# A change to a kernel

A Trainium2 kernel in Tile for eight cores. Each change is traced through the code before it is run; then its result is given, and at the end why.

## The inputs

From the reference program:

~~~python
kernel_name = 'mk_vit_tower_d1_tok_img256_r4_f80869'
~~~

The reference program's inputs, by name, type and shape, before any split over the cores:

~~~text
x: bfloat16 [16, 1, 224, 224]
L0_tok_W: bfloat16 [64, 64]
L0_tok_b: bfloat16 [64]
L0_attn_W_ih: bfloat16 [64, 64]
L0_attn_W_hh: bfloat16 [64, 64]
L0_attn_b_ih: bfloat16 [64]
L0_attn_b_hh: bfloat16 [64]
L0_ffn_gate_w: bfloat16 [64, 16]
L0_ffn_gate_b: bfloat16 [16]
L0_ffn_w1: bfloat16 [16, 64, 128]
L0_ffn_b1: bfloat16 [16, 128]
L0_ffn_w2: bfloat16 [16, 128, 64]
L0_ffn_b2: bfloat16 [16, 64]
L0_ffn_gamma: bfloat16 [64]
L0_ffn_beta: bfloat16 [64]
~~~

## The kernel

This version passes the check below. Lines that stand in the diff are not repeated here, as marked.

~~~python
from contextlib import ExitStack
import ml_dtypes
import numpy as np
import concourse.bass as bass
from concourse import mybir
F32 = mybir.dt.float32
BF16 = mybir.dt.bfloat16
F16 = mybir.dt.float16
ACTF = mybir.ActivationFunctionType
ALU = mybir.AluOpType
PSUM = bass.MemoryType.PSUM
T, E = 16, 16
CH = [(0, 4), (4, 4), (8, 4), (12, 4)]
EPS = 1e-5
def input_shard_spec():
    return {"x": (None, None, ("core_a", "core_b"), "hbm")}
def _constants():
    q = np.zeros((64, 64), np.float64)
    for m in range(63):
        q[m, : m + 1] = 1.0
        q[m, m + 1] = -(m + 1)
        q[m] /= np.sqrt((m + 1) * (m + 2))
    qt = q.T
    c = np.zeros((128, 6, 128), np.float64)
    c[:64, 0, :64] = qt
    c[:64, 0, 64:] = qt
    c[64, 0, 63] = 1.0
    c[64, 0, 127] = 1.0
    c[:, 1, :] = np.eye(128)
    for j in range(2):
        s = slice(64 * j, 64 * j + 64)
        c[64 * j : 64 * j + 63, 2, j] = 1.0 / 64
        c[64 * j : 64 * j + 64, 2, 2 + j] = 1.0 / 64
        c[s, 3, s] = qt
        c[s, 4, s] = q
        c[s, 5, :64] = np.eye(64)
        c[s, 5, 64:] = np.eye(64)
    return c.reshape(128, 768).astype(np.float16)
def _selectors():
    c = np.zeros((68, 17, 128), np.float16)
    for j in range(2):
        for e in range(17):
# ... lines 43 to 48 stand in the diff
def _body(tc, ins, outs):
# ... lines 50 to 64 stand in the diff
        ps = ctx.enter_context(tc.tile_pool(name="ps", bufs=1, space=PSUM))
        dp = ctx.enter_context(tc.tile_pool(name="dp", bufs=1, space=bass.MemoryType.DRAM))
# ... lines 67 to 73 stand in the diff
            PE.matmul(o, lhsT=lhsT, rhs=rhs, start=True, stop=True)
        xin = sb([112, 8, 112], BF16, "xin")
        identb = sb([128, 128], BF16, "identb")
        cstA = sb([128, 3, 128], F16, "cstA")
        cstB = sb([128, 3, 128], F16, "cstB")
        sel = sb([68, 17, 128], F16, "sel")
        W = sb([64, 2, 64], BF16, "W")
        Wih = sb([64, 64], BF16, "Wih")
        Whh = sb([64, 2, 64], BF16, "Whh")
        bcol = sb([65, 1], BF16, "bcol")
        bhc = sb([128, 1], BF16, "bhc")
        boc = sb([128, 1], BF16, "boc")
        gamb = sb([128, 1], BF16, "gamb")
        w1r = sb([65, 16, 128], BF16, "w1r")
        gwr = sb([64, 16], BF16, "gwr")
        gbr = sb([98, 16], BF16, "gbr")
        w2r = sb([128, 16, 64], BF16, "w2r")
        b2r = sb([128, 2, 64], BF16, "b2r")
        def two(name):
            return ins[name][:, :].unsqueeze(1).broadcast_to([64, 2, 64])
        def col(name):
            return ins[name][:].unsqueeze(1)
        dum = sb([1, 2], F32, "dum")
        nhalf = sb([98, 4], F32, "nhalf")
        WqB = sb([128, 128], F16, "WqB")
        WTB = sb([128, 128], BF16, "WTB")
        WhhB = sb([128, 128], BF16, "WhhB")
        WihB = sb([128, 128], F16, "WihB")
        gqB = sb([128, 32], F16, "gqB")
        GG = [sb([98, 2, 128], F16, f"GG{k}") for k in range(2)]
        c3 = cdram[:, :].rearrange("p (s c) -> p s c", s=6)
        SP.dma_start(out=xin[:], in_=ins["x"][:, 0].rearrange("t (i p) w -> (t i) p w", p=8))
        ACT.dma_start(out=cstA[:], in_=c3[:, 0:3])
        DVE.memset(dum[:, 0:1], 0.0)
        ACT.activation(out=dum[:, 1:2], in_=dum[:, 0:1], func=ACTF.Tanh)
        SP.dma_start(out=W[:], in_=two("L0_tok_W"))
        for t_ in (WqB, WihB, WhhB, WTB, gqB, b2r):
            DVE.memset(t_[:], 0.0)
        DVE.memset(bcol[64:65, :], 1.0)
        POOL.dma_start(out=bcol[0:64, :], in_=col("L0_tok_b"))
        SP.dma_start(out=Wih[:], in_=ins["L0_attn_W_ih"][:, :])
        SP.dma_start(out=Whh[:], in_=two("L0_attn_W_hh"))
        POOL.dma_start(out=bhc[0:64, :], in_=col("L0_attn_b_ih"))
        POOL.dma_start(out=bhc[64:128, :], in_=col("L0_attn_b_hh"))
        SP.dma_start(out=w1r[0:64], in_=ins["L0_ffn_w1"].rearrange("e h f -> h e f"))
        SP.dma_start(out=w1r[64:65], in_=ins["L0_ffn_b1"][:, :].unsqueeze(0))
        SP.dma_start(out=cstB[:], in_=c3[:, 3:6])
        SP.dma_start(out=w2r[:], in_=ins["L0_ffn_w2"].rearrange("e f h -> f e h"))
        SP.dma_start(out=gwr[:], in_=ins["L0_ffn_gate_w"][:, :])
        SP.dma_start(out=gbr[:], in_=ins["L0_ffn_gate_b"][:].unsqueeze(0).broadcast_to([98, 16]))
        SP.dma_start(out=sel[:], in_=sdram[:, :].rearrange("p (s c) -> p s c", s=17))
        SP.dma_start(out=b2r[34:50, 0, :], in_=ins["L0_ffn_b2"][:, :])
        SP.dma_start(out=b2r[51:67, 1, :], in_=ins["L0_ffn_b2"][:, :])
        for j in (0, 64):
            SP.dma_start(out=gamb[j : j + 64, :], in_=col("L0_ffn_gamma"))
        SP.dma_start(out=boc[0:64, :], in_=col("L0_ffn_beta"))
        SP.dma_start(out=boc[64:128, :], in_=col("L0_tok_b"))
        SP.dma_start(out=identb[:], in_=idram[:, :])
        POOL.memset(nhalf[:], -0.5)
        for k in range(2):
            POOL.memset(GG[k][:], 0.0)
            POOL.memset(GG[k][:, :, 50:51], 1.0)
            POOL.memset(GG[k][:, :, 67:68], 1.0)
        C1, IDH = cstA[:, 0, :], cstA[:, 1, :]
        V12, V3 = cstA[:, 2, 0:2], cstA[:, 2, 2:4]
# ... lines 139 to 198 stand in the diff
        def eps_add(v_ps, n, name):
            vs = wk.tile([98, 2 * n], F32, name=f"vs{name}", tag=f"vs{n}")
            DVE.tensor_scalar(out=vs[:], in0=v_ps, scalar1=EPS, scalar2=None, op0=ALU.add)
            return vs
        def rsqrt(vs, n, name, dt):
            rs = wk.tile([98, 2 * n], dt, name=f"rs{name}", tag=f"rs{n}{dt}")
            POOL.tensor_tensor(out=rs[:], in0=vs[:], in1=nhalf[:, 0 : 2 * n], op=ALU.pow)
            return rs
        def spread(rs, b_ps, n):
            for k in range(n):
                for j in range(2):
                    mm1(
                        b_ps[64 * j : 64 * j + 64, 98 * k : 98 * k + 98],
                        rs[:, 2 * k + j : 2 * k + j + 1].broadcast_to([98, 64]), IDH[0:98, 0:98],
                    )
        u1 = [sb([128, 196], F16, f"u1_{g}") for g in range(4)]
# ... lines 215 to 320 stand in the diff
        for c, (t0, n) in enumerate(CH):
# ... lines 322 to 396 stand in the diff
                        in0=L["th"][:].rearrange("n (k a) e -> n k a e", a=2)[:, :, a, :],
# ... lines 398 to 417 stand in the diff
                        in_=gdr[c][r0:r1, :].rearrange("e n -> (e n)").unsqueeze(0)
# ... lines 419 to 589 stand in the diff
~~~

## The check

Each version is built for the chip and then run in the instruction-level simulator with its race detector on. The run must end, and the outputs must be finite and agree with the reference within bounds. A version can fail by a data race, a semaphore race, a deadlock, NaN or inf, wrong values, a read of memory that it has not written, or a refusal by the build. The simulator fills memory that was never written with NaN and refuses most reads of bytes that still belong to an earlier tile. Tile gives a tile its slot at its first write; tiles of one tag take their slots in the order in which the code first writes them, while other ready work may be reordered; a deadlock over slots is found when the kernel is built.

## Change 1, to the kernel above

~~~diff
--- before.py
+++ after.py
@@ -43,6 +43,53 @@
             c[17 * j + e, e, 64 * j : 64 * j + 63] = 1.0
             c[34 + 17 * j + e, e, 64 * j + 63] = 1.0
     return c.reshape(68, 17 * 128)
+class Planner:
+    TAIL = dict(PE=0.18, ACT=0.14, DVE=0.13, POOL=0.08, SP=0.0)
+    def __init__(self):
+        self.ops = []
+        self.done = {}
+        self.slots = dict(z=4, m=2, y0=1, y1=1)
+    def ready(self, **at):
+        self.done.update(at)
+    def op(self, name, pri, eng, fn, after="", take=(), give=(), tail=None):
+        self.ops.append((pri, len(self.ops), name, eng, fn, after.split(), take, give, tail))
+    def run(self):
+        todo = sorted(self.ops, key=lambda o: o[:2])
+        free = dict.fromkeys(self.TAIL, 0.0)
+        events = []
+        now, order = 0.0, []
+        while todo:
+            for e in [e for e in events if e[0] <= now]:
+                events.remove(e)
+                for tag in e[1]:
+                    self.slots[tag] += 1
+            started = False
+            for o in todo:
+                pri, _, name, eng, fn, after, take, give, tail = o
+                if any(self.done.get(a, 1e9) > now for a in after):
+                    continue
+                if any(self.slots[t] < take.count(t) for t in take):
+                    continue
+                idle = [e for e in eng if free[e] <= now]
+                if not idle:
+                    continue
+                e = min(idle, key=lambda x: eng[x])
+                for t in take:
+                    self.slots[t] -= 1
+                free[e] = now + eng[e]
+                end = free[e] + (self.TAIL[e] if tail is None else tail)
+                self.done[name] = end
+                if give:
+                    events.append((end, give))
+                todo.remove(o)
+                order.append(o)
+                fn(e)
+                started = True
+                break
+            if not started:
+                later = [t for t in list(free.values()) + list(self.done.values()) + [e[0] for e in events] if t > now]
+                assert later, [o[2] for o in todo][:20]
+                now = min(later)
 def kernel(tc, ins, outs):
     with tc.manual_schedule():
         _body(tc, ins, outs)
@@ -50,15 +97,12 @@
     nc = tc.nc
     out = outs[0]
     PE, ACT, DVE, POOL, SP = nc.tensor, nc.scalar, nc.vector, nc.gpsimd, nc.sync
+    ENG = dict(ACT=ACT, DVE=DVE, POOL=POOL)
     cdram = nc.inline_tensor(_constants(), name="kconst")
     sdram = nc.inline_tensor(_selectors(), name="ksel")
     idram = nc.inline_tensor(np.eye(128).astype(ml_dtypes.bfloat16), name="kident")
-    plan = []
-    def at(t, fn, *a, **k):
-        plan.append((t, len(plan), lambda: fn(*a, **k)))
-    def run():
-        for _, _, fn in sorted(plan, key=lambda p: p[:2]):
-            fn()
+    plan = Planner()
+    op = plan.op
     with ExitStack() as ctx:
         pool = ctx.enter_context(tc.tile_pool(name="sb", bufs=1))
         wk = ctx.enter_context(tc.tile_pool(name="wk", bufs=2))
@@ -67,7 +111,7 @@
         def sb(shape, dt, name):
             return pool.tile(shape, dt, name=name)
         def bank(name, tag, shape=(128, 512), dt=F32):
-            return ps.tile(list(shape), dt, name=name, tag=tag, bufs=4 if tag == "z" else 1)
+            return ps.tile(list(shape), dt, name=name, tag=tag, bufs=dict(z=4, m=2).get(tag, 1))
         def mm(o, lhsT, rhs, start, stop):
             PE.matmul(o, lhsT=lhsT, rhs=rhs, start=start, stop=stop, skip_group_check=True)
         def mm1(o, lhsT, rhs):
@@ -139,60 +183,72 @@
         QTB, QB, DUP = cstB[:, 0, :], cstB[:, 1, :], cstB[:, 2, :]
         Wd = W[:].rearrange("d a k -> d (a k)")
         Whd = Whh[:].rearrange("d a k -> d (a k)")
-        def blk(dst, src, w=64, e1=DVE.tensor_copy, e2=DVE.tensor_copy):
-            e1(out=dst[0:64, 0:w], in_=src[0:64])
-            e2(out=dst[64:128, w : 2 * w], in_=src[64:128])
+        def cp(e, out, in_):
+            (ACT.copy if e == "ACT" else ENG[e].tensor_copy)(out=out, in_=in_)
+        EITHER = lambda n: dict(ACT=0.055 + n / 1200, DVE=0.066 + n / 960)
+        S = {}
+        def blk_ops(name, pri, dst, src, after, w=64, give=()):
+            for j in range(2):
+                op(
+                    f"{name}{j}", pri, EITHER(w),
+                    lambda e, j=j: cp(e, dst[64 * j : 64 * j + 64, w * j : w * j + w], src()[64 * j : 64 * j + 64]),
+                    after + (f" {name}0" if j else ""), give=give if j else (),
+                )
+        plan.ready(
+            xin=2.85, cstA=3.2, W=3.3, bcol=3.2, bhc=4.0, Wih=3.8, Whh=4.4, w1r=6.1, cstB=6.4, w2r=7.9,
+            gwr=8.0, gbr=8.1, sel=9.2, b2r=9.2, gamb=10.2, boc=11.4, identb=11.9,
+        )
         xp = sb([112, 7, 2, 8, 8], BF16, "xp")
         xT = sb([128, T, 7, 7], BF16, "xT")
         ihT = sb([64, 64], BF16, "ihT")
-        S = {}
-        def xp_copy(a, cp):
-            cp(
+        for a in range(2):
+            op(f"xp{a}", 0, dict(DVE=0.185), lambda e, a=a: DVE.tensor_copy(
                 out=xp[:, :, a],
                 in_=xin[:].rearrange("n p (j a q) -> n j a p q", a=2, q=8)[:, :, a],
-            )
-        def wq():
+            ), "xin")
+        def wq(e):
             S["wq"] = bank("wq", "y0")
             mm1(S["wq"][:, 0:64], Wd, C1[0:64, 0:64])
-            blk(WqB, S["wq"][:, 0:64])
+        op("wq", 0, dict(PE=0.054), wq, "W cstA", ["y0"])
+        blk_ops("WqB", 0, WqB, lambda: S["wq"][:, 0:64], "wq", give=["y0"])
         def transposes(h):
             j0, j1 = ((0, 4), (4, 7))[h]
-            S["xt", h] = bank(f"xt{h}", "z", (128, 4, 112))
-            for j in range(j0, j1):
-                mm1(
-                    S["xt", h][:, j - j0, :], xp[:, j].rearrange("n a p q -> n (a p q)"),
-                    IDH[0:112, 0:112],
-                )
-        def xT_copy(h, t0, t1, cp):
+            def fn(e):
+                S["xt", h] = bank(f"xt{h}", "z", (128, 4, 112))
+                for j in range(j0, j1):
+                    mm1(
+                        S["xt", h][:, j - j0, :], xp[:, j].rearrange("n a p q -> n (a p q)"),
+                        IDH[0:112, 0:112],
+                    )
+            op(f"tr{h}", 0, dict(PE=0.094 * (j1 - j0)), fn, "xp0 xp1 cstA", ["z"])
+        def xT_copy(h, t0, t1, eng, pri):
             j0, j1 = ((0, 4), (4, 7))[h]
-            src = S["xt", h][:, 0 : j1 - j0, 7 * t0 : 7 * t1]
-            cp(
-                out=xT[:, t0:t1, :, j0:j1].rearrange("k t i j -> k (t i) j"),
-                in_=src.rearrange("k j n -> k n j"),
+            op(
+                f"xT{h}{t0}", pri, {k: v for k, v in EITHER(7 * (t1 - t0) * (j1 - j0)).items() if k in eng},
+                lambda e: cp(
+                    e, xT[:, t0:t1, :, j0:j1].rearrange("k t i j -> k (t i) j"),
+                    S["xt", h][:, 0 : j1 - j0, 7 * t0 : 7 * t1].rearrange("k j n -> k n j"),
+                ),
+                f"tr{h}" + (f" xT{h}0" if t0 else ""), give=["z"] if t0 else [],
             )
-        def wih_a():
+        for h in range(2):
+            transposes(h)
+            xT_copy(h, 0, 4, ("DVE", "ACT")[h], 0)
+            xT_copy(h, 4, 16, ("DVE", "ACT")[h], 2)
+        def wi(e):
             S["wi"] = bank("wi", "y1")
             mm1(S["wi"][0:64, 0:64], Wih[:], IDH[0:64, 0:64])
-            ACT.copy(out=ihT[:], in_=S["wi"][0:64, 0:64])
-        def wih_b():
-            S["wh"] = bank("wh", "y1")
+            mm1(S["wi"][:, 64:128], Whd, IDH[0:64, 0:64])
+        def wh(e):
+            S["wh"] = bank("wh", "z")
             mm1(S["wh"][:, 0:64], C1[0:64, :], ihT[:])
-            mm1(S["wh"][:, 64:128], Whd, IDH[0:64, 0:64])
-            blk(WihB, S["wh"][:, 0:64])
-            blk(WhhB, S["wh"][:, 64:128])
+        op("wi", 3, dict(PE=0.11), wi, "Wih Whh cstA", ["y1"])
+        op("ihT", 3, EITHER(64), lambda e: cp(e, ihT[:], S["wi"][0:64, 0:64]), "wi")
+        blk_ops("WhhB", 4, WhhB, lambda: S["wi"][:, 64:128], "wi ihT", give=["y1"])
+        op("wh", 3, dict(PE=0.054), wh, "ihT", ["z"])
+        blk_ops("WihB", 3, WihB, lambda: S["wh"][:, 0:64], "wh", give=["z"])
         def xTs(t0, n):
             return xT[:, t0 : t0 + n].rearrange("k t i j -> k (t i j)")
-        at(2.81, xp_copy, 0, DVE.tensor_copy)
-        at(2.82, xp_copy, 1, DVE.tensor_copy)
-        at(2.9, wq)
-        at(3.3, transposes, 0)
-        at(3.6, transposes, 1)
-        at(3.9, xT_copy, 0, 0, 4, DVE.tensor_copy)
-        at(4.1, xT_copy, 1, 0, 4, ACT.copy)
-        at(4.15, xT_copy, 0, 4, 16, DVE.tensor_copy)
-        at(4.3, xT_copy, 1, 4, 16, ACT.copy)
-        at(4.35, wih_a)
-        at(5.5, wih_b)
         def var_mm(sq, var_w, v_ps, n):
             for k in range(n):
                 mm1(v_ps[:, 2 * k : 2 * k + 2], sq[:, 98 * k : 98 * k + 98], var_w)
@@ -215,106 +271,121 @@
         def bias_q(o, n):
             return (o, C1[0:65, :], bcol[:].broadcast_to([65, n]))
         def ln1(g):
-            def h_mm():
+            def h_mm(e):
                 S["h", g] = bank(f"h{g}", "z", (128, 196))
                 mm(*bias_q(S["h", g][:], 196), True, False)
                 mm(S["h", g][:], WqB[:], xTs(4 * g, 4), False, True)
-            def square():
-                S["sq", g] = wk.tile([128, 196], BF16, name=f"sqa{g}", tag="sq")
+            def square(e):
+                S["sq", g] = wk.tile([128, 196], BF16, name=f"sqa{g}", tag=f"sqa{g}", bufs=1)
                 ACT.activation(out=S["sq", g][:], in_=S["h", g][:], func=ACTF.Square)
-            def v1_copy():
+            def v1_copy(e):
                 S["v1", g] = wk.tile([128, 196], F32, name=f"v1_{g}", tag=f"v1_{g}", bufs=1)
-                DVE.tensor_copy(out=S["v1", g][:], in_=S["h", g][:])
-            def var():
+                cp(e, S["v1", g][:], S["h", g][:])
+            def var(e):
                 S["vb", g] = bank(f"vb{g}", "m")
                 var_mm(S["sq", g], V12, S["vb", g][0:98, 0:4], 2)
-            def eps():
+            def eps(e):
                 S["vs", g] = eps_add(S["vb", g][0:98, 0:4], 2, f"a{g}")
-            def pw():
+            def pw(e):
                 S["rs", g] = rsqrt(S["vs", g], 2, f"a{g}", F16)
-            def spr():
+            def spr(e):
                 S["sp", g] = bank(f"sp{g}", "z", (128, 196))
                 spread(S["rs", g], S["sp", g], 2)
-            def mul():
+            def mul(e):
                 DVE.tensor_tensor(out=u1[g][:], in0=S["v1", g][:], in1=S["sp", g][:], op=ALU.mult)
-            def x_part():
-                if g % 2 == 0:
-                    S["rnn", g // 2] = bank(f"rnn{g // 2}", ("r", "y0")[g // 2], (128, 8, 49))
-                    mm(
-                        S["rnn", g // 2][:].rearrange("k t n -> k (t n)"), DUP,
-                        bhc[:].broadcast_to([128, 392]), True, False,
-                    )
+            def x_bias(e):
+                S["rnn", g // 2] = bank(f"rnn{g // 2}", ("m", "y0")[g // 2], (128, 8, 49))
+                mm(
+                    S["rnn", g // 2][:].rearrange("k t n -> k (t n)"), DUP,
+                    bhc[:].broadcast_to([128, 392]), True, False,
+                )
+            def x_part(e):
                 dst = S["rnn", g // 2][:, 4 * (g % 2) : 4 * (g % 2) + 4].rearrange("k t n -> k (t n)")
                 mm(dst, WihB[:], u1[g][:], False, False)
-            at((4.43, 4.65, 5.6, 5.75)[g], h_mm)
-            at((4.78, 5.0, 5.95, 6.3)[g], square)
-            at((5.03, 6.05, 7.5, 7.85)[g], v1_copy)
-            at((5.13, 5.3, 6.3, 6.65)[g], var)
-            at((5.42, 5.6, 6.6, 7.55)[g], eps)
-            at((5.62, 6.61, 7.6, 8.6)[g], pw)
-            at((6.75, 7.72, 8.75, 9.75)[g], spr)
-            at((7.2, 8.2, 9.2, 10.2)[g], mul)
-            at((7.6, 8.6, 9.6, 10.6)[g], x_part)
-        T_R = 7.95
-        SR = 0.5
+            p = (0.5, 5, 8, 10)[g]
+            op(f"h{g}", p, dict(PE=0.33), h_mm, f"bcol WqB1 xT00 xT10" + (" xT04 xT14" if g else ""), ["z"])
+            op(f"sqa{g}", p, dict(ACT=0.214), square, f"h{g}")
+            op(f"v1{g}", p + 0.3, EITHER(196), v1_copy, f"h{g} sqa{g}", give=["z"])
+            op(f"va{g}", p, dict(PE=0.1), var, f"sqa{g}", ["m"])
+            op(f"ea{g}", p, dict(DVE=0.069), eps, f"va{g}", give=["m"])
+            op(f"pa{g}", p, dict(POOL=0.983), pw, f"ea{g}" + (f" pa{g - 1}" if g else ""))
+            op(f"sp{g}", p, dict(PE=0.33), spr, f"pa{g} cstA", ["z"])
+            op(f"u{g}", p, dict(DVE=0.273), mul, f"sp{g} v1{g}", give=["z"])
+            if g % 2 == 0:
+                op(f"xb{g // 2}", p, dict(PE=0.33), x_bias, "bhc cstB " + ("ea0" if g == 0 else "ea3"), (["m"], ["y0"])[g // 2])
+            op(f"x{g}", p, dict(PE=0.163), x_part, f"u{g} WihB1 xb{g // 2}")
         for g in range(4):
             ln1(g)
         R = [sb([128, n, 49], F16, f"R{c}") for c, (t0, n) in enumerate(CH)]
         where = [(c, t - t0) for c, (t0, n) in enumerate(CH) for t in range(t0, t0 + n)]
         def rnn_step(t):
-            dst = S["rnn", t // 8][:, t % 8, :]
+            dst = lambda: S["rnn", t // 8][:, t % 8, :]
+            def step(e):
+                c, tl = where[t - 1]
+                mm(dst(), WhhB[:], R[c][:, tl, :], False, True)
+            def tanh(e):
+                c, tl = where[t]
+                ACT.activation(out=R[c][:, tl, :], in_=dst(), func=ACTF.Tanh)
             if t:
-                c, tl = where[t - 1]
-                mm(dst, WhhB[:], R[c][:, tl, :], False, True)
-            c, tl = where[t]
-            ACT.activation(out=R[c][:, tl, :], in_=dst, func=ACTF.Tanh)
+                op(f"rm{t}", 0, dict(PE=0.041), step, f"r{t - 1} x{t // 4} WhhB1")
+            op(
+                f"r{t}", 0, dict(ACT=0.092), tanh, f"rm{t}" if t else "x0",
+                give=["m"] if t == 7 else ["y0"] if t == 15 else [],
+            )
         for t in range(T):
-            at(T_R + SR * t, rnn_step, t)
+            rnn_step(t)
         w1q = sb([128, 16, 128], F16, "w1q")
         gbf = sb([98, 4, 16], F32, "gbf")
         w2c = sb([128, 16, 64], BF16, "w2c")
+        w2s = sb([128, 16], F32, "w2s")
+        w2m = sb([128, 16], F32, "w2m")
+        b2s = sb([128, 2], F32, "b2s")
+        b2m = sb([128, 2], F32, "b2m")
         b2c = sb([128, 2, 64], F32, "b2c")
         b2h = sb([128, 128], F16, "b2h")
         gamf = sb([128, 1], F32, "gamf")
         def w1_prep(k):
-            p_ = bank(f"w1p{k}", "z")
-            mm1(p_[:], C1[0:65, :], w1r[:, 4 * k : 4 * k + 4, :].rearrange("h e f -> h (e f)"))
-            w1d = w1q[:, 4 * k : 4 * k + 4, :].rearrange("h e f -> h (e f)")
-            if k % 2:
-                DVE.tensor_scalar(out=w1d, in0=p_[:], scalar1=0.5, scalar2=None, op0=ALU.mult)
-            else:
-                ACT.mul(out=w1d, in_=p_[:], mul=0.5)
-        def gq_prep():
-            p_ = bank("gqp", "y1")
-            mm1(p_[:, 0:16], C1[0:64, :], gwr[:])
-            blk(gqB, p_[:, 0:16], 16)
-            POOL.tensor_copy(out=gbf[:], in_=gbr[:].unsqueeze(1).broadcast_to([98, 4, 16]))
-        def center(dst, src, n, name):
-            s_ = sb([128, n], F32, f"cs{name}")
-            DVE.reduce_sum(out=s_[:], in_=src, axis=mybir.AxisListType.X)
-            POOL.tensor_scalar(out=s_[:], in0=s_[:], scalar1=1.0 / 64, scalar2=None, op0=ALU.mult)
-            POOL.tensor_tensor(
-                out=dst, in0=src, in1=s_[:].unsqueeze(2).broadcast_to([128, n, 64]), op=ALU.subtract
-            )
-        def w2_prep():
-            center(w2c[:], w2r[:], 16, "w2")
-        def b2_prep():
-            center(b2c[:], b2r[:], 2, "b2")
-            POOL.tensor_scalar(
-                out=b2h[:], in0=b2c[:].rearrange("k a h -> k (a h)"), scalar1=0.5, scalar2=None,
-                op0=ALU.mult,
-            )
-            POOL.tensor_copy(out=gamf[:], in_=gamb[:])
-        def wt_prep():
-            p_ = bank("wtp", "z")
-            mm1(p_[:, 0:64], Wd, IDH[0:64, 0:64])
-            blk(WTB, p_[:, 0:64])
+            def m_(e):
+                S["w1", k] = bank(f"w1p{k}", "z")
+                mm1(S["w1", k][:], C1[0:65, :], w1r[:, 4 * k : 4 * k + 4, :].rearrange("h e f -> h (e f)"))
+            def c_(e):
+                w1d = w1q[:, 4 * k : 4 * k + 4, :].rearrange("h e f -> h (e f)")
+                if e == "DVE":
+                    DVE.tensor_scalar(out=w1d, in0=S["w1", k][:], scalar1=0.5, scalar2=None, op0=ALU.mult)
+                else:
+                    ACT.mul(out=w1d, in_=S["w1", k][:], mul=0.5)
+            op(f"w1m{k}", 12 + 0.5 * k, dict(PE=0.43), m_, "w1r", ["z"])
+            op(f"w1q{k}", 12 + 0.5 * k, EITHER(512), c_, f"w1m{k}", give=["z"])
         for k in range(4):
-            at((5.95, 6.4, 7.1, 8.1)[k], w1_prep, k)
-        at(8.7, gq_prep)
-        at(11.05, w2_prep)
-        at(13.65, b2_prep)
-        at(14.55, wt_prep)
+            w1_prep(k)
+        def gqm(e):
+            S["gq"] = bank("gqp", "z")
+            mm1(S["gq"][:, 0:16], C1[0:64, :], gwr[:])
+        op("gqm", 9, dict(PE=0.03), gqm, "gwr", ["z"])
+        blk_ops("gqB", 9, gqB, lambda: S["gq"][:, 0:16], "gqm", 16, give=["z"])
+        op("gbf", 9, dict(POOL=0.18), lambda e: POOL.tensor_copy(
+            out=gbf[:], in_=gbr[:].unsqueeze(1).broadcast_to([98, 4, 16])), "gbr")
+        def center(dst, src, s_, m_, a, b, name, pri, after):
+            n = b - a
+            op(f"{name}a", pri, dict(DVE=0.07 + n * 0.067), lambda e: DVE.reduce_sum(
+                out=s_[:, a:b], in_=src[:, a:b], axis=mybir.AxisListType.X), after)
+            op(f"{name}b", pri, dict(POOL=0.2), lambda e: POOL.tensor_scalar(
+                out=m_[:, a:b], in0=s_[:, a:b], scalar1=1.0 / 64, scalar2=None, op0=ALU.mult), f"{name}a")
+            op(f"{name}c", pri, dict(POOL=0.1 + n * 0.115), lambda e: POOL.tensor_tensor(
+                out=dst[:, a:b], in0=src[:, a:b],
+                in1=m_[:, a:b].unsqueeze(2).broadcast_to([128, n, 64]), op=ALU.subtract), f"{name}b")
+        for k in range(4):
+            center(w2c, w2r, w2s, w2m, 4 * k, 4 * k + 4, f"w2{k}", 14 + 0.3 * k, "w2r")
+        center(b2c, b2r, b2s, b2m, 0, 2, "b2", 17, "b2r")
+        op("b2h", 17, dict(POOL=0.49), lambda e: POOL.tensor_scalar(
+            out=b2h[:], in0=b2c[:].rearrange("k a h -> k (a h)"), scalar1=0.5, scalar2=None, op0=ALU.mult),
+            "b2c")
+        op("gamf", 18, dict(POOL=0.12), lambda e: POOL.tensor_copy(out=gamf[:], in_=gamb[:]), "gamb")
+        def wtm(e):
+            S["wt"] = bank("wtp", "z")
+            mm1(S["wt"][:, 0:64], Wd, IDH[0:64, 0:64])
+        op("wtm", 17, dict(PE=0.054), wtm, "r7", ["z"])
+        blk_ops("WTB", 17, WTB, lambda: S["wt"][:, 0:64], "wtm", give=["z"])
         v16 = [sb([128, 49 * n], F16, f"v16_{c}") for c, (t0, n) in enumerate(CH)]
         gT = [sb([128, 49 * n], F16, f"gT{c}") for c, (t0, n) in enumerate(CH)]
         gB, gdr = {}, {}
@@ -322,75 +393,75 @@
             if c:
                 gB[c] = sb([128, 17, 49 * n], F16, f"gB{c}")
                 gdr[c] = dp.tile([68, 49 * n], F16, name=f"gdr{c}")
-        def gate(c, t):
+        def gate(c, p):
             t0, n = CH[c]
             cw, nk = 49 * n, n // 2
             G = 2 * nk
             L = {}
-            EW = DVE if c < 2 else POOL
             gg = GG[c % 2]
             sc = gg[:, 0:nk, 0:34].rearrange("n k (a e) -> n k a e", a=2)
             gp = gg[:, 0:nk, 34:68].rearrange("n k (a e) -> n k a e", a=2)
-            def q_mm():
-                L["q"] = bank(f"q{c}", "y1" if c == 1 else "m")
+            def q_mm(e):
+                L["q"] = bank(f"q{c}", "m")
                 L["qp"], L["vp"] = L["q"][:, 0:cw], L["q"][0:98, 200 : 200 + G]
                 mm(*bias_q(L["qp"], cw), True, False)
                 mm(L["qp"], WqB[:], xTs(t0, n), False, False)
                 mm(L["qp"], QTB, R[c][:].rearrange("k t n -> k (t n)"), False, True)
-            def v_copy():
-                DVE.tensor_copy(out=v16[c][:], in_=L["qp"])
-            def square():
+            def v_copy(e):
+                cp(e, v16[c][:], L["qp"])
+            def square(e):
                 L["sq"] = wk.tile([128, cw], BF16, name=f"sqb{c}", tag="sqb")
-                EW.tensor_tensor(out=L["sq"][:], in0=v16[c][:], in1=v16[c][:], op=ALU.mult)
-            def var():
+                ENG[e].tensor_tensor(out=L["sq"][:], in0=v16[c][:], in1=v16[c][:], op=ALU.mult)
+            def logits(e):
                 for k in range(nk):
                     mm1(
                         L["q"][0:98, 256 + 32 * k : 288 + 32 * k], v16[c][:, 98 * k : 98 * k + 98],
                         gqB[:],
                     )
+            def var(e):
                 var_mm(L["sq"], V12, L["vp"], nk)
-            def eps():
+            def eps(e):
                 L["vs"] = eps_add(L["vp"], nk, f"b{c}")
-            def pw():
+            def pw(e):
                 L["rs"] = rsqrt(L["vs"], nk, f"b{c}", F32)
                 L["rs4"] = L["rs"][:].rearrange("n (k a) -> n k a", k=nk)
-            def rs_col():
+            def rs_col(e):
                 POOL.tensor_copy(out=sc[:, :, :, 16], in_=L["rs4"])
-            def scale():
+            def scale(e):
                 L["lr"] = wk.tile([98, G, 16], F32, name=f"lr{c}", tag="lr")
                 DVE.tensor_tensor(
                     out=L["lr"][:],
                     in0=L["q"][0:98, 256 : 256 + 16 * G].rearrange("n (g e) -> n g e", g=G),
                     in1=L["rs"][:].unsqueeze(2).broadcast_to([98, G, 16]), op=ALU.mult,
                 )
-            def bias():
+            def bias(e):
                 L["lg"] = wk.tile([98, G, 16], F32, name=f"lg{c}", tag="lg")
-                EW.tensor_tensor(out=L["lg"][:], in0=L["lr"][:], in1=gbf[:, 0:G], op=ALU.add)
-            def top():
+                ENG[e].tensor_tensor(out=L["lg"][:], in0=L["lr"][:], in1=gbf[:, 0:G], op=ALU.add)
+            def top(e):
                 L["mx"] = wk.tile([98, G, 8], F32, name=f"mx{c}", tag="mx")
                 for k in range(G):
                     DVE.max(out=L["mx"][:, k, :], in_=L["lg"][:, k, :])
-            def mean():
+            def mean(e):
                 L["sm"] = wk.tile([98, G], F32, name=f"sm{c}", tag="sm")
-                EW.tensor_tensor(
+                ENG[e].tensor_tensor(
                     out=L["sm"][:], in0=L["mx"][:, :, 0], in1=L["mx"][:, :, 1], op=ALU.add
                 )
-            def mask():
+            def mask(e):
                 L["mk"] = wk.tile([98, G, 16], F32, name=f"mk{c}", tag="mk")
                 DVE.tensor_tensor(
                     out=L["mk"][:], in0=L["lg"][:],
                     in1=L["mx"][:, :, 1:2].broadcast_to([98, G, 16]), op=ALU.is_ge,
                 )
-            def diff():
+            def diff(e):
                 L["dl"] = wk.tile([98, G, 16], F32, name=f"dl{c}", tag="dl")
                 DVE.scalar_tensor_tensor(
                     out=L["dl"][:], in0=L["sm"][:].unsqueeze(2).broadcast_to([98, G, 16]),
                     scalar=-0.5, in1=L["lg"][:], op0=ALU.mult, op1=ALU.add,
                 )
-            def tanh():
+            def tanh(e):
                 L["th"] = wk.tile([98, G, 16], F32, name=f"th{c}", tag="th")
                 ACT.activation(out=L["th"][:], in_=L["dl"][:], func=ACTF.Tanh)
-            def plain():
+            def plain(e):
                 for a in range(2):
                     DVE.scalar_tensor_tensor(
                         out=gp[:, :, a, 0:16],
@@ -398,20 +469,20 @@
                         scalar=1.0, in1=L["mk"][:].rearrange("n (k a) e -> n k a e", a=2)[:, :, a, :],
                         op0=ALU.add, op1=ALU.mult,
                     )
-            def scaled():
-                EW.tensor_tensor(
+            def scaled(e):
+                ENG[e].tensor_tensor(
                     out=sc[:, :, :, 0:16], in0=gp[:, :, :, 0:16],
                     in1=L["rs4"].unsqueeze(3).broadcast_to([98, nk, 2, 16]), op=ALU.mult,
                 )
-            def trans():
-                L["t"] = bank(f"t{c}", "r" if c in (1, 2) else "m", (128, cw))
+            def trans(e):
+                L["t"] = bank(f"t{c}", "m", (128, cw))
                 for k in range(nk):
                     mm1(L["t"][:, 98 * k : 98 * k + 98], gg[:, k, :], IDH[0:98, 0:98])
-            def g_copy():
-                ACT.copy(out=gT[c][:], in_=L["t"][:])
-            def put():
+            def g_copy(e):
+                cp(e, gT[c][:], L["t"][:])
+            def put(e):
                 SP.dma_start(out=gdr[c][:], in_=gT[c][0:68, :])
-            def get(j):
+            def get(e, j):
                 for r0, r1, d0, d1 in ((17 * j, 17 * j + 17, 0, 63), (34 + 17 * j, 51 + 17 * j, 63, 64)):
                     SP.dma_start(
                         out=gB[c][64 * j + d0 : 64 * j + d1].rearrange("p e n -> p (e n)"),
@@ -419,171 +490,203 @@
                         .broadcast_to([d1 - d0, 17 * cw]),
                     )
             slow = 1.0 if c < 2 else 1.15
-            for dt, fn in (
-                (0.23, q_mm), (0.58, v_copy), (0.95, square), (1.28, var), (1.55, eps), (1.75, pw),
-                (2.84, rs_col), (2.83, scale), (3.08, bias), (3.35, top), (3.83, mean), (3.9, mask),
-                (4.04, diff), (4.3, tanh), (4.58, plain), (4.92, scaled), (5.18, trans), (5.52, g_copy),
-            ):
-                at(t + dt * slow, fn)
+            DP = (lambda d, pl: dict(DVE=d)) if c == 0 else (lambda d, pl: dict(POOL=pl))
+            f = n / 4
+            N = lambda s: f"{s}{c}"
+            last = t0 + n - 1
+            op(N("q"), p, dict(PE=0.5 * f), q_mm, f"r{last} cstB bcol WqB1", ["m"])
+            op(N("v"), p, dict(DVE=0.066 + 0.2 * f) if c == 0 else EITHER(cw), v_copy, N("q"))
+            op(N("s"), p, DP(0.171, 0.51), square, N("v"))
+            op(N("l"), p, dict(PE=0.06), logits, N("v") + " gqB1")
+            op(N("va_"), p, dict(PE=0.1), var, N("s") + " " + N("l"))
+            op(N("e"), p, dict(DVE=0.069), eps, N("va_"))
+            op(N("p"), p, dict(POOL=0.34 + 0.64 * f), pw, N("e"))
+            op(N("rc"), p + 0.1, dict(POOL=0.126), rs_col, N("p") + (f" tt{c - 2}" if c > 1 else ""))
+            op(N("sc"), p, dict(DVE=0.135), scale, N("p"), give=["m"])
+            op(N("bi"), p, DP(0.135, 0.275), bias, N("sc") + " gbf")
+            op(N("tp"), p, dict(DVE=0.085 * G), top, N("bi"))
+            op(N("mn"), p, DP(0.073, 0.154), mean, N("tp"))
+            op(N("mk"), p + 0.05, dict(DVE=0.135), mask, N("tp"))
+            op(N("df"), p, dict(DVE=0.135), diff, N("mn"))
+            op(N("th"), p, dict(ACT=0.147), tanh, N("df"))
+            op(N("pl"), p, dict(DVE=0.204), plain, N("th") + " " + N("mk") + (f" tt{c - 2}" if c > 1 else ""))
+            op(N("sd"), p, DP(0.135, 0.25), scaled, N("pl"))
+            op(N("tt"), p, dict(PE=0.17), trans, N("sd") + " " + N("rc"), ["m"])
+            op(N("gT"), p, EITHER(cw), g_copy, N("tt"), give=["m"])
             if c:
-                at(t + 5.9 * slow, put)
-                at(t + 5.9 * slow + 2.0, get, 0)
-                at(t + 5.9 * slow + 2.05, get, 1)
-        def moe(c, t, P, tx):
+                op(N("put"), p, dict(SP=0.57), put, N("gT"), tail=1.5)
+                op(N("get0"), p, dict(SP=1.2), lambda e: get(e, 0), N("put"), tail=2.9)
+                op(N("get1"), p, dict(SP=1.2), lambda e: get(e, 1), N("put") + " " + N("get0"), tail=2.9)
+        def moe(c, p0, P):
             t0, n = CH[c]
             cw = 49 * n
             ge = 392 // cw
             NG = 16 // ge
             L = {}
-            def xs_alloc():
+            def xs_alloc(e):
                 L["xs"] = wk.tile([128, 17, cw], F16, name=f"xs{c}", tag=f"xs{n}")
-            def xs_psum(e0, ne):
-                b_ = bank(f"gb{c}_{e0}", "z", (128, ge, cw))
-                for e in range(ne):
-                    mm1(b_[:, e], sel[:, e0 + e, :], gT[c][0:68, :])
+            def spread_gates(e, e0, ne):
+                L["gb", e0] = bank(f"gb{c}_{e0}", "z", (128, ge, cw))
+                for i in range(ne):
+                    mm1(L["gb", e0][:, i], sel[:, e0 + i, :], gT[c][0:68, :])
+            def xs_psum(e, e0, ne):
+                b_ = L["gb", e0]
                 DVE.tensor_tensor(
                     out=L["xs"][:, e0 : e0 + ne, :],
                     in0=v16[c][:].unsqueeze(1).broadcast_to([128, ne, cw]), in1=b_[:, 0:ne], op=ALU.mult,
                 )
-            def xs_sbuf(e0, ne):
+            def xs_sbuf(e, e0, ne):
                 DVE.tensor_tensor(
                     out=L["xs"][:, e0 : e0 + ne, :],
                     in0=v16[c][:].unsqueeze(1).broadcast_to([128, ne, cw]),
                     in1=gB[c][:, e0 : e0 + ne, :], op=ALU.mult,
                 )
-            def first(p):
-                if p == 0:
-                    L["y"] = [bank(f"y{c}_{r}", f"y{r}", (128, cw)) for r in range(2)]
+            def first(e, p):
                 L["z", p] = [bank(f"z{c}_{p}_{j}", "z", (128, ge, cw)) for j in range(2)]
                 for el in range(ge):
-                    e = ge * p + el
+                    x = ge * p + el
                     for j in range(2):
                         for f in range(2):
                             mm(
                                 L["z", p][j][64 * f : 64 * f + 64, el],
-                                w1q[64 * j : 64 * j + 64, e, 64 * f : 64 * f + 64],
-                                L["xs"][64 * j : 64 * j + 64, e, :], True, True,
+                                w1q[64 * j : 64 * j + 64, x, 64 * f : 64 * f + 64],
+                                L["xs"][64 * j : 64 * j + 64, x, :], True, True,
                             )
-            def evac(p, j):
-                h_ = wk.tile([128, ge * cw], BF16, name=f"h{c}_{p}_{j}", tag="h", bufs=8)
+            def evac(e, p, j):
+                h_ = wk.tile([128, ge * cw], BF16, name=f"h{c}_{p}_{j}", tag="h", bufs=16)
                 L["h", p, j] = h_
                 hd = h_[:].rearrange("f (e n) -> f e n", e=ge)
-                if c and j == 1 and p % 2 == 1:
+                if e == "DVE":
                     DVE.tensor_relu(out=hd, in_=L["z", p][j][:])
                 else:
                     ACT.activation(out=hd, in_=L["z", p][j][:], func=ACTF.Relu)
-            def second(p):
+            def second(e, p):
+                if p == 0:
+                    L["y"] = [bank(f"y{c}_{r}", f"y{r}", (128, cw)) for r in range(2)]
                 for el in range(ge):
-                    e = ge * p + el
+                    x = ge * p + el
                     for j in range(2):
                         for r in range(2):
                             mm(
                                 L["y"][r][64 * j : 64 * j + 64, :],
-                                w2c[64 * r : 64 * r + 64, e, :],
+                                w2c[64 * r : 64 * r + 64, x, :],
                                 L["h", p, j][64 * r : 64 * r + 64, el * cw : (el + 1) * cw],
-                                e == 0, e == 15 and r == 1,
+                                x == 0, x == 15 and r == 1,
                             )
-            def rest():
+            def rest(e):
                 mm(L["y"][0][:], b2h[:], gT[c][:], False, False)
                 mm(L["y"][0][:], QB, L["xs"][:, 16, :], False, True)
+            N = lambda s, *a: f"{s}{c}" + "".join(f"_{x}" for x in a)
+            sem = 392 / 1200
+            for p in range(NG):
+                ne = ge if p < NG - 1 or c == 0 else ge + 1
+                pr = p0 + p * P
+                if c == 0:
+                    op(N("gb", p), pr - 1.0, dict(PE=sem), lambda e, p=p: spread_gates(e, ge * p, ge), N("gT") + " sel", ["z"])
+                    op(N("xs", p), pr - 1.0, dict(DVE=0.477), lambda e, p=p: (xs_alloc(e) if p == 0 else None, xs_psum(e, ge * p, ge)), N("gb", p), give=["z"])
+                else:
+                    op(N("xs", p), pr - 1.5, dict(DVE=0.07 + 0.102 * ne * n / 4), lambda e, p=p, ne=ne: (xs_alloc(e) if p == 0 else None, xs_sbuf(e, ge * p, ne)),
+                       N("get0") + " " + N("get1") + " " + N("v") + (f" rest{c - 2}" if c > 1 else ""))
+                op(N("f", p), pr, dict(PE=sem), lambda e, p=p: first(e, p), N("xs", p) + f" w1q{(ge * p) // 4}" + (" " + N("f", p - 1) if p else ""), ["z", "z"])
+                for j in range(2):
+                    op(N("h", p, j), pr + 0.3, EITHER(392), lambda e, p=p, j=j: evac(e, p, j), N("f", p) + (f" s_{c - 1}_{p}" if c else ""), give=["z"])
+                op(N("s_", p), pr + 1.0, dict(PE=sem), lambda e, p=p: second(e, p),
+                   N("h", p, 0) + " " + N("h", p, 1) + f" w2{(ge * p) // 4}c" + (" " + N("s_", p - 1) if p else ""), ["y0", "y1"] if p == 0 else [])
+            pe = p0 + NG * P
             if c == 0:
-                at(tx, xs_alloc)
-                for p in range(NG):
-                    at(tx + max(0, p - 1) * P, xs_psum, ge * p, ge)
-                at(tx + NG * P, xs_psum, 16, 1)
-            else:
-                at(tx, xs_alloc)
-                for p in range(NG):
-                    ne = ge if p < NG - 1 else ge + 1
-                    at(tx + (p + 0.5) * P, xs_sbuf, ge * p, ne)
-            for p in range(NG):
-                at(t + p * P, first, p)
-                at(t + p * P + 0.4, evac, p, 0)
-                at(t + p * P + 0.41, evac, p, 1)
-                at(t + (p + 2) * P + 0.05, second, p)
-            at(t + (NG + 1) * P + 0.1, rest)
+                op(N("gb", "u"), pe - 1.0, dict(PE=sem / 2), lambda e: spread_gates(e, 16, 1), N("gT") + " sel", ["z"])
+                op(N("xs", "u"), pe - 1.0, dict(DVE=0.27), lambda e: xs_psum(e, 16, 1), N("gb", "u") + " " + N("xs", 0), give=["z"])
+            op(N("rest"), pe + 1.0, dict(PE=0.33), rest, N("s_", NG - 1) + " b2h " + (N("xs", "u") if c == 0 else N("xs", NG - 1)))
             return L
         mine = [sb([98, n // 2, 128], BF16, f"mine{c}") for c, (t0, n) in enumerate(CH)]
-        recv = [[sb([14, 8, 896], BF16, f"recv{c}_{k}") for k in range(n // 2)] for c, (t0, n) in enumerate(CH)]
-        def finish(c, t, M, cc):
+        recv = [sb([7 * n, 8, 896], BF16, f"recv{c}") for c, (t0, n) in enumerate(CH)]
+        def finish(c, p, M, cc):
             t0, n = CH[c]
             cw, nk = 49 * n, n // 2
             L = {}
-            def res():
-                L["b"] = bank(f"ob{c}", "r")
+            def res(e):
+                L["b"] = bank(f"ob{c}", "m")
                 L["hr"], L["vp"] = L["b"][:, 256 : 256 + cw], L["b"][0:98, 200 : 200 + 2 * nk]
                 mm(L["hr"], DUP, boc[:].broadcast_to([128, cw]), True, False)
                 mm(L["hr"], WTB[:], xTs(t0, n), False, False)
                 mm(L["hr"], IDH, R[c][:].rearrange("k t n -> k (t n)"), False, True)
-            def half():
+            def half(e):
                 L["y1"] = wk.tile([128, cw], F32, name=f"y1_{c}", tag="y1")
-                ACT.copy(out=L["y1"][:], in_=M["y"][1][:])
-            def total():
+                cp(e, L["y1"][:], M["y"][1][:])
+            def total(e):
                 L["yy"] = wk.tile([128, cw], F32, name=f"yy{c}", tag="yy")
                 DVE.tensor_tensor(out=L["yy"][:], in0=L["y1"][:], in1=M["y"][0][:], op=ALU.add)
-            def square():
+            def square(e):
                 L["sq"] = wk.tile([128, cw], BF16, name=f"sqc{c}", tag="sqc")
-                ACT.activation(out=L["sq"][:], in_=L["yy"][:], func=ACTF.Square)
-            def var():
+                if e == "ACT":
+                    ACT.activation(out=L["sq"][:], in_=L["yy"][:], func=ACTF.Square)
+                else:
+                    DVE.tensor_tensor(out=L["sq"][:], in0=L["yy"][:], in1=L["yy"][:], op=ALU.mult)
+            def var(e):
                 var_mm(L["sq"], V3, L["vp"], nk)
-            def eps():
+            def eps(e):
                 L["vs"] = eps_add(L["vp"], nk, f"c{c}")
-            def pw():
+            def pw(e):
                 L["rs"] = rsqrt(L["vs"], nk, f"c{c}", F16)
-            def spr():
+            def spr(e):
                 spread(L["rs"], L["b"][:, 0:cw], nk)
-            def norm():
+            def norm(e):
                 L["t1"] = wk.tile([128, cw], F32, name=f"t1{c}", tag="t1")
                 DVE.scalar_tensor_tensor(
                     out=L["t1"][:], in0=L["yy"][:], scalar=gamf[:, 0:1], in1=L["b"][:, 0:cw],
                     op0=ALU.mult, op1=ALU.mult,
                 )
-            def add():
+            def add(e):
                 L["o"] = wk.tile([128, cw], BF16, name=f"o{c}", tag="o")
                 DVE.tensor_tensor(out=L["o"][:], in0=L["t1"][:], in1=L["hr"], op=ALU.add)
-            def trans():
-                L["op"] = bank(f"op{c}", "r", (98, nk, 128), BF16)
+            def trans(e):
+                L["op"] = bank(f"op{c}", "m", (98, nk, 128), BF16)
                 for k in range(nk):
                     PE.transpose(L["op"][:, k, :], L["o"][:, 98 * k : 98 * k + 98], identb[:])
-            def m_copy():
-                ACT.copy(out=mine[c][:], in_=L["op"][:])
-            def send():
+            def m_copy(e):
+                cp(e, mine[c][:], L["op"][:])
+            def send(e):
                 L["inc"] = 0
                 for k in range(nk):
                     L["inc"] += cc.remote_dma_broadcast_einops(
-                        recv[c][k][:], mine[c][:, k, :], remote_sem=cc.sems[c],
+                        recv[c][14 * k : 14 * k + 14], mine[c][:, k, :], remote_sem=cc.sems[c],
                         repeat="R (p j) f -> S p R (j f)", sizes={"j": 7},
                     )
-            def store():
-                cc.wait_inc(cc.sems[c], L["inc"], acquire=[r[:] for r in recv[c]])
+            def store(e):
+                cc.wait_inc(cc.sems[c], L["inc"], acquire=[recv[c][:]])
                 for k in range(nk):
                     for tl in range(2):
                         (SP, ACT if t0 + n == T else SP)[tl].dma_start(
                             out=out[t0 + 2 * k + tl].rearrange("(a i b j) d -> i a (b j d)", a=4, i=7, b=2),
-                            in_=recv[c][k][7 * tl : 7 * tl + 7].rearrange("i (a b) f -> i a (b f)", a=4),
+                            in_=recv[c][14 * k + 7 * tl : 14 * k + 7 * tl + 7].rearrange("i (a b) f -> i a (b f)", a=4),
                         )
-            slow = 1.0 if t0 + n == T else 1.2
-            for dt, fn in (
-                (-0.2, res), (0.0, half), (0.36, total), (0.78, square), (1.2, var), (1.45, eps),
-                (1.65, pw), (2.75, spr), (3.15, norm), (3.6, add), (4.05, trans), (4.4, m_copy),
-                (4.8, send), (7.2, store),
-            ):
-                at(t + dt * slow, fn)
+            N = lambda s: f"{s}{c}"
+            f = n / 4
+            last = t0 + n - 1
+            near = f"s_{c}_{16 // (392 // cw) - 2}"
+            op(N("res"), p - 0.5, dict(PE=0.5 * f), res, f"r{last} boc cstB WTB1 {near}", ["m"])
+            op(N("hf"), p, EITHER(cw), half, N("rest"), give=["y1"])
+            op(N("to"), p, dict(DVE=0.273), total, N("hf"), give=["y0"])
+            op(N("sq"), p, dict(ACT=0.257, DVE=0.28), square, N("to"))
+            op(N("vc"), p, dict(PE=0.1), var, N("sq") + " " + N("res"))
+            op(N("ec"), p, dict(DVE=0.069), eps, N("vc"))
+            op(N("pc"), p, dict(POOL=0.34 + 0.64 * f), pw, N("ec"))
+            op(N("spr"), p, dict(PE=0.33 * f), spr, N("pc"))
+            op(N("no"), p, dict(DVE=0.333), norm, N("spr") + " gamf")
+            op(N("ad"), p, dict(DVE=0.273), add, N("no"), give=["m"])
+            op(N("to_"), p, dict(PE=0.15), trans, N("ad") + " identb", ["m"])
+            op(N("mc"), p, EITHER(256 * f), m_copy, N("to_"), give=["m"])
+            op(N("send"), p, dict(POOL=0.2), send, N("mc"), tail=3.5)
+            op(N("st"), p, dict(SP=0.57 * n / (2 if last == T - 1 else 1)), store, N("send"))
         with tc.collective(
-            replica_groups=[list(range(8))], shared_outs=[r[:] for rc in recv for r in rc], sems=len(CH)
+            replica_groups=[list(range(8))], shared_outs=[r[:] for r in recv], sems=len(CH)
         ) as cc:
-            tm = T_R + 3 * SR + 6.9
+            P = 0.75
+            tm = 16.5
             for c, (t0, n) in enumerate(CH):
-                P = 0.86 if c == 0 else 0.75
-                tg = (T_R + 3 * SR, T_R + 7 * SR + 0.6, 15.2, 20.6)[c]
-                gate(c, tg)
                 NG = 16 // (392 // (49 * n))
-                tx = tm - 0.9
-                if c:
-                    got = tg + 5.9 * (1.0 if c < 2 else 1.15) + 5.3
-                    tm = max(got + 0.6, tm)
-                    tx = max(tm - 0.75 * NG * P, got)
-                M = moe(c, tm, P, tx)
-                finish(c, tm + (NG + 2.3) * P, M, cc)
+                gate(c, (4, 13, 18, 24)[c])
+                M = moe(c, tm, P)
                 tm += NG * P
-            run()
+                finish(c, 0 if c == len(CH) - 1 else tm + 4, M, cc)
+            plan.run()
~~~

### Trace

1. The diff, hunk by hunk.
 - `Planner` is new. It emits an op when its `after` names are done in model time, its `take` tags are free and an engine is idle; `give` returns tags at the op's end.
 - `bank` now has `z` 4, `m` 2, `y0` 1, `y1` 1; tag `r` is gone.
 - The setup copies, `wi`/`wh` and `xT` become ops; the `Whh` product moves to `S["wi"][:, 64:128]`.
 - `ln1`: `sqa{g}` gets its own tags; `xb` is split off, with `rnn0` on `m`.
 - `rnn_step`, `w1_prep`, `center` become ops; `w2` is cut into four pieces, with `w2s`/`w2m` and `b2s`/`b2m`.
 - `gate`, `moe`, `finish` become ops; tag `h` goes to 16 slots.
 - `recv` becomes one `[28, 8, 896]` tile per chunk, sliced at `14*k`.

2. PSUM and SBUF space. Banks: 4+2+1+1 = 8, the whole of PSUM. SBUF: `h` grows by 8 × 784 = 6272 B and `sqa` by 784 B; the small columns add under 200 B. `recv` falls from 8 × 14336 to 4 × 14336 B, a saving of 57344 B. The net is smaller.

3. Does any `give` come before a tile's last access?
 - `wi` is read by `ihT`, `WhhB0`, `WhhB1`; only `WhhB1` gives `y1`, and `blk_ops("WhhB", ..., "wi ihT"...)` puts `ihT` first.
 - `xt` gives at `xT{h}4`, which names `xT{h}0`.
 - `h{g}` gives at `v1{g}`, which names `sqa{g}`.
 - `rnn0` gives `m` at `r7`, the end of the chain through `rm7`.
 - `q{c}` gives at `sc`: `v`, `l`, `e` precede `p`, and `p` precedes `sc`.
 - `ob{c}` gives at `ad`, the reader of `hr`.
 - `y1` gives at `hf`, `y0` at `to`, each the last reader.
 So the emitted order never needs a bank whose old reader is still to come.

4. Can the planner starve over `m`? `xb0` holds one from `ea0` until `r7`. `va1` needs the other, and `ea1` returns it. `q0` may hold it until `sc0`; that chain takes only `z` for `gqm`. `t{c}` takes `m` after `sc` returned it, and `op{c}` after `ad` returned it. No op holds `m` while its own release needs a second. This also needs any free slot to be usable: slots come from a free pool, so the long-lived `rnn0` does not stop its neighbour cycling.

5. Can it starve over `z` or `y`? `first` takes two `z`, returned by `h{c}_{p}_{j}`, which for c = 1 wait for `s_0_p`. That needs `f0_p`, which has the lower priority number and input ready much earlier; `xs1` waits for `put1`, `get01` and `get11`. `s_0_0` takes `y0` and `y1`: `rnn1` returns `y0` at `r15`, `WhhB1` returns `y1`. `s_1_0` takes them after `hf0`/`to0`, and finish 0 needs only `m`. No cycle appears.

6. Tag `h`, 16 slots. For c = 0, p = 0..7 and j = 0, 1 make 16 tiles. For c = 1, `h1_p_j` names `s_0_p`; at p = 0 two old tiles are released, at p = 3 eight, at p = 7 all sixteen. The count always suffices.

7. `vs2` and `rs2` have two slots shared by several stages. Could a third `vs2` be written before the first reader is emitted? For gates and finishes a pending `vs` implies a held `m`, so at most two are pending. In `ln1`, `ea3` reuses the slot of `ea1`, read by `pa1`. Roughly, h0 starts near 4.35, `pa0` near 5.7, `pa1` near 6.8; `ea3` follows h3 (priority 10) near 7. The order is close. If `ea3` came first, VectorE would wait for GpSimd's `pa1`, whose inputs are the earlier `ea1` and `nhalf`; no cycle over engines.

8. A sharper question: gate's `rs` in F32 is read until `sd{c}`, after `m` was returned at `sc{c}`. `p3` takes the slot of gate 1, and `sd1` is on GpSimd too, so `p3` emitted before `sd1` would block its own queue. With x0's end as zero: q1 starts near 4, `p1` near 6, `sc1` ends near 7.4. `tt0` (priority 4) was waiting for `m` and takes it then, so q3 gets a bank near 8.1. Then come `v3`, `s3`, `va_3`, `e3`, all at priority 24 behind moe 0 at about 15 to 24; with no contention `p3` would be near 10.3. `sd1`, priority 13, lands near 10 even if `p2` delays `mn1`. Contention likely pushes `p3` later more than `sd1`. It closes by estimate rather than by a named dependency. `sd0` against `p2` (6.5 against 7.9) has more room, and `sd0` is on VectorE.

9. Producers before readers in emission order.
 - `h{g}` names `bcol WqB1 xT00 xT10`, plus `xT04 xT14` for g > 0.
 - `rm4` names `x1`, `rm8` `x2`, `rm15` `x3`.
 - `f0_p` names `w1q{p//2}`, and `s_0_p` names `w2{p//2}c`: p = 0 gives 0, p = 3 gives 1, p = 7 gives 3.
 - `rest` names `b2h` and the xs that writes row 16: `xs0_u` for c = 0; for c > 0 the last p writes 14..16 (`ne` = 3).
 - `GG` reuse: `rc2`, `pl2` name `tt0`; `rc3`, `pl3` name `tt1`.
 - `xs2` names `rest0`, so two `xs4` slots suffice.
 - `L["xs"]` is made by p = 0, which is first by priority and by `gb` order.

10. Name clashes in `done`: `v10` (ln1) against `v0`, `va0` against `va_0`, `s0` against `s_0_0`, `get01` and `get11`, `to0` and `to_0`, `w20a` and `b2a` are all distinct.

11. PSUM bits. `xb` starts the bank before `x{g}` and `rm`, which use `False`. In `q{c}` the `start=True` logits and var come after the third `qp` matmul; the Trainium skill's PSUM page says such a start clears bits, not data, so `qp` and the logits survive. In `wi` both products are single matmuls at different columns.

12. Engine legality. `EITHER` allows only ACT and DVE for PSUM sources. GpSimd gets `v16`, `lr`, `mx`, `gp`, `w2s`, `w2r`, all SBUF, so its ban from PSUM is kept. The new VectorE square reads `yy` from SBUF.

13. Exchange. `recv[c][14*k : 14*k + 14]` for k = 0, 1 covers 0..13 and 14..27 of 28; the einops still has p = 14 from 98/7. Stores read rows 0, 7, 14, 21, seven each. `acquire=[recv[c][:]]` covers both sends and the wait is still for the sum `L["inc"]`. How the broadcast treats a destination at partition 14 is not printed.

14. Forecast. No write, read or wait was found out of order. The riskiest new access is the `rs2` slot reused by `p3` while `sd1` still reads, closed by `tt0` taking the bank before q3 and by gate priorities 13 against 24. A build deadlock is the residual risk; a pass is expected.

Verdict before the run: it passes the check (chance of passing: 74 in 100).

### Result

The version passed the check.

## Why change 1 passed

A near version deadlocked:

~~~text
concourse.bass_interp.DeadlockException: Deadlock detected!
Tile h2_4_0_1103 (needed by I-1104, InstActivation from kernel.py::562) is waiting for a slot of tag 'h' of pool 'wk' (bufs=8); all of that tag's slots are held by h2_0_0_1025, h2_0_1_1027, h2_1_0_1052, h2_1_1_1064, h2_2_0_1069, h2_2_1_1081, h2_3_0_1083, h2_3_1_1085.
Tile z2_6_0_1121 (needed by I-1123, InstMatmult from kernel.py::116) is waiting for a slot of tag 'z' of pool 'ps' (bufs=4); all of that tag's slots are held by z2_4_0_1087, z2_4_1_1088, z2_5_0_1105, z2_5_1_1106.
If the tiles on a line above must be live at the same time, raise bufs= for their tag or give some of them another tag.
[cut]
~~~

From that version to this one (the hunks that bear on the fault; 3 others are left out):

~~~diff
--- before.py
+++ after.py
@@ -554,5 +554,5 @@
                             )
             def evac(e, p, j):
-                h_ = wk.tile([128, ge * cw], BF16, name=f"h{c}_{p}_{j}", tag="h", bufs=8)
+                h_ = wk.tile([128, ge * cw], BF16, name=f"h{c}_{p}_{j}", tag="h", bufs=16)
                 L["h", p, j] = h_
                 hd = h_[:].rearrange("f (e n) -> f e n", e=ge)
@@ -590,5 +590,5 @@
                 op(N("f", p), pr, dict(PE=sem), lambda e, p=p: first(e, p), N("xs", p) + f" w1q{(ge * p) // 4}" + (" " + N("f", p - 1) if p else ""), ["z", "z"])
                 for j in range(2):
-                    op(N("h", p, j), pr + 0.3, EITHER(392), lambda e, p=p, j=j: evac(e, p, j), N("f", p), give=["z"])
+                    op(N("h", p, j), pr + 0.3, EITHER(392), lambda e, p=p, j=j: evac(e, p, j), N("f", p) + (f" s_{c - 1}_{p}" if c else ""), give=["z"])
                 op(N("s_", p), pr + 1.0, dict(PE=sem), lambda e, p=p: second(e, p),
                    N("h", p, 0) + " " + N("h", p, 1) + f" w2{(ge * p) // 4}c" + (" " + N("s_", p - 1) if p else ""), ["y0", "y1"] if p == 0 else [])
~~~

`Planner` counts only `z`, `m`, `y0` and `y1`; tag `h` is not in `slots`, so its slot count does not stop evacuations from running ahead of `second`. This is where the near version deadlocked. `s_2_0` cannot be emitted until `y0` and `y1` come back from chunk 1's `hf1` and `to1`, while in the near version `f2_p` needs only `xs2_p`, its `w1q` piece, `f2_{p-1}`, `z` and an idle engine, and its evacuations name only `f2_p`.

The near version ran into exactly that. The eight `h2_0_0` to `h2_3_1` tiles held all `bufs=8`, `h2_4_0` waited on ScalarE, and `z2_6_0` waited because the full `z` tag needs `h2_4_*` and `h2_5_*` to drain. The message is cut before the loop closes; likely the `second` or `hf1` work that would lead to freeing the slots stood behind these two on their queues (`to1`, on VectorE, waits for `hf1`).

Here a chunk has `NG` = 16 // 2 = 8 pairs, so 16 tiles, and `bufs=16` holds a whole chunk. The added `f" s_{c - 1}_{p}"` emits the reader of `h{c-1}_p_j` before `h{c}_p_j` takes its place, so each wait for an `h` slot points at an instruction already emitted. Either line alone: not run. The rule comes from the code and the message: a slot is awaited in emission order, and where the work that leads to its release would stand behind the waiting write, the planner must order that release first, or the tag needs more `bufs=` or some of its tiles another tag.

The trace in hindsight. The forecast was right. Step 6 decided it, counting 16 tiles per chunk against 16 slots and tying each reuse to `s_0_p`. Step 5 covers the neighbouring `z` and `y` waits. The final step named the `rs2` slot as the riskiest, but the near version's message shows that tag `h` was the sharper risk; step 6 had closed it.

One sentence of step 4 is false: "No op holds `m` while its own release needs a second." `rnn0` holds an `m` until `r7`, and `r7` needs `x1`, which goes back through `u1`, `sp1`, `pa1` and `ea1` to `va1`, and `va1` takes an `m`. The conclusion stands because the other `m` slot comes back on its own: `ea1` returns it for `va1`, and `sc0` returns it for `q0`, whose chain needs no second `m`.

Steps 7 and 8 rested on estimated planner times, and step 13 left open the broadcast to partition 14. The pass shows that the emitted order did not deadlock over `vs2` or `rs2`, and that the builder and the simulator accept that destination; the chip was not run.

To carry over. When a hand-written planner emits instructions in its own order, list every pool tag it does not count and check that each reuse of a slot names, as a dependency, the last reader of the tile it displaces, or that this reader cannot stand behind the waiting write.
